# A change to a kernel

A Trainium2 kernel in raw Bass. Each change is traced through the code before it is run; then its result is given, and at the end why.

## The inputs

From the reference program:

~~~python
kernel_name = 'mk_vit_tower_postln_d1_tok_img768_r4_c46509'
~~~

The reference program's inputs, by name, type and shape:

~~~text
x: float32 [64, 3, 96, 96]
L0_tok_ln_gamma: float32 [3840]
L0_tok_ln_beta: float32 [3840]
L0_tok_W: float32 [192, 3840]
L0_tok_b: float32 [192]
L0_attn_Wq: float32 [192, 192]
L0_attn_bq: float32 [192]
L0_attn_Wk: float32 [192, 192]
L0_attn_bk: float32 [192]
L0_attn_Wv: float32 [192, 192]
L0_attn_bv: float32 [192]
L0_attn_rel_table: float32 [255, 192]
L0_attn_Wpk: float32 [192, 192]
L0_attn_bpk: float32 [192]
L0_attn_Wpq: float32 [192, 192]
L0_attn_bpq: float32 [192]
L0_attn_Wo: float32 [192, 192]
L0_attn_bo: float32 [192]
L0_ffn_g1: float32 [192]
L0_ffn_b1: float32 [192]
L0_ffn_g2: float32 [192]
L0_ffn_b2: float32 [192]
L0_ffn_Wr: float32 [192]
L0_ffn_br: float32 []
L0_ffn_Wq: float32 [192, 192]
L0_ffn_bq: float32 [192]
L0_ffn_Wk: float32 [192, 192]
L0_ffn_bk: float32 [192]
L0_ffn_Wv: float32 [192, 192]
L0_ffn_bv: float32 [192]
L0_ffn_Wo: float32 [192, 192]
L0_ffn_bo: float32 [192]
L0_ffn_Wm: float32 [192, 192]
L0_ffn_bm: float32 [192]
L0_ffn_W1: float32 [192, 768]
L0_ffn_bf1: float32 [768]
L0_ffn_W2: float32 [768, 192]
L0_ffn_bf2: float32 [192]
~~~

## The kernel

This version passes the check below. Parts that the changes do not touch are left out, as marked.

~~~python
from contextlib import ExitStack
import concourse.bass as bass
from concourse import mybir
F32 = mybir.dt.float32
ALU = mybir.AluOpType
ACT = mybir.ActivationFunctionType
AX = mybir.AxisListType
P = 128
B = 64
GRID = 6
T = GRID * GRID
D = 192
HALF = D // 2
H = 12
DH = D // H
FF = 4 * D
CH = 3
PATCH = 16
PDIM = PATCH * PATCH * 5 * CH
EPS = 1e-5
NT = B * T // P
TPR = NT // GRID
TOK = B * T
CHUNK = TPR * P
REL = 2 * T - 1
WIN = T + 1
NB = 12
NQ = NB // 2 + 1
ROW = CH * NQ * B
QW = NQ * B
GQ = 3
NR = 4
H3 = 3
GW = H3 * DH
OROWS = 64 + GW
HT_COLS = H * T
PAIRS = B // 2
NSEL = 5
SLOT = NSEL + 1
BIAS_ROWS = ["tok_b", "bv1", "bo1", "b1", "bm", "bo2", "bf2"]
COLS = ["bq1", "bk1", "bpk", "bpq", "bq2", "bk2", "g1", "b1", "g2", "b2", "bv2"]
WCH = 24
NMIX = 9
WRAW = WCH + 6
def build(nc, x, wtok, gam, bet, watt, wout, relt, wffn, w2, brow, col, bf1, br, cst, lower, out):
    with ExitStack() as ctx:
        def sb(name, shape):
            return ctx.enter_context(nc.sbuf_tensor(name, shape, F32))
        def sem(name):
            return ctx.enter_context(nc.semaphore(name))
# ... lines 51 to 59 left out
        bias = sb("bias", [P, len(BIAS_ROWS), D])
        cs = sb("cs", [P, 2 * P + 6 + 2 + 2 + 1 + T])
        colb = sb("colb", [HALF, 2 * len(COLS)])
        bf1s = sb("bf1s", [P, FF // P])
        brs = sb("brs", [P, 1])
        st = sb("st", [P, 128])
        ident = cs[:, 0:P]
        ident2 = cs[:, P:2 * P]
        hmask = cs[0:HALF, 2 * P:2 * P + 6]
        emask = cs[0:HALF, 2 * P + 6:2 * P + 8]
        sidem = cs[:, 2 * P + 8:2 * P + 10]
        imgc = cs[:, 2 * P + 10:2 * P + 11]
        rowc = cs[:, 2 * P + 11:2 * P + 11 + T]
        def brow_bc(name):
            return bias[:, BIAS_ROWS.index(name), :]
        def fcol(name, m):
            k = 2 * COLS.index(name) + m
            return colb[:, k:k + 1]
# ... lines 78 to 120 left out
        FFC = 5 * D + 1 + FF
# ... lines 122 to 170 left out
        idx = ctx.enter_context(nc.sbuf_tensor("idx", [P, 4], mybir.dt.uint32))
# ... lines 172 to 175 left out
        bank = ctx.enter_context(nc.psum_tensor("bank", [P, 8, 512], F32))
        vd = nc.dram_tensor("v_scratch", [TOK, D], F32, kind="Internal").ap()
        v2d = nc.dram_tensor("v2_scratch", [TOK, D], F32, kind="Internal").ap()
        nd = nc.dram_tensor("normed_scratch", [TOK, D], F32, kind="Internal").ap()
        sd = nc.dram_tensor("chosen_scratch", [TOK, D], F32, kind="Internal").ap()
        cd = nc.dram_tensor("c_scratch", [B, T, HT_COLS], F32, kind="Internal").ap()
# ... lines 182 to 238 left out
        s_inv = sem("probs_inv")
        s_nrm = sem("probs_ready")
        pt_ps = sem("probsT_ps")
        pt_sb = sem("probsT_ready")
# ... lines 243 to 315 left out
        XCH = [(0, 1), (1, 3), (3, 5), (5, 7), (7, 9), (9, 11), (11, 12)]
        xv = xs
        def window(i):
            return [(a, 2 * i - 1 + a) for a in range(4) if 0 <= 2 * i - 1 + a < NB]
        def load_x(eng, k):
            r0, r1 = XCH[k]
            for h in range(2):
                eng.dma_start(xs[64 * h:64 * h + 64, r0:r1, :, 1 - h:NQ - h, :],
                              x[64 * h:64 * h + 64, r0:r1, :, :, :]).then_inc(s_x[k], 16)
# ... lines 325 to 328 left out
            def load_w(k):
                sp.dma_start(wraw[:, 6 * k:6 * k + 6, :], wtok[:, 6 * k:6 * k + 6, :]).then_inc(s_w[k], 16)
# ... lines 331 to 353 left out
            def load_c(g):
                if g >= 2:
                    sp.wait_ge(s_sum, 2 * g - 2)
                for ib in range(2):
                    sp.dma_start(cring[64 * ib:64 * ib + T, g % 2, :, :],
                                 cd[4 * g + ib:4 * g + ib + 3:2, :, :].rearrange("n i c -> i n c")
                                 ).then_inc(c_in[g % 2], 16)
            def load_v(g):
                if g >= 2:
                    sp.wait_ge(o_ps, 2 * g - 2)
                if g == 0:
                    sp.wait_ge(pad_zero, 1)
                for r in range(H3):
                    sp.dma_start(vbd[T * r:T * r + T, g % 2, :, :].rearrange("p n (k c) -> p (n k) c", c=GW)[:, :, r * DH:(r + 1) * DH],
                                 vd.rearrange("(t b) (k c) -> t (b k) c", b=B, c=GW)[:, 16 * g:16 * g + 16, r * DH:(r + 1) * DH]
                                 ).then_inc(v_in[g % 2], 16)
# ... lines 370 to 393 left out
            def load_chosen(i):
                if i >= 4:
                    sp.wait_ge(h2_ready, TPR * (i - 3))
                sp.dma_start(scr[:, TPR * (i % 4):TPR * (i % 4) + TPR, :],
                             sd[i * CHUNK:(i + 1) * CHUNK, :].rearrange("(n p) o -> p n o", p=P)).then_inc(sc_in[i % 4], 16)
            sp.wait_ge(sc_out, 48)
            for i in range(4):
                load_chosen(i)
            for n in range(NT):
                if n in (0, TPR):
                    load_chosen(4 + n // TPR)
                sp.wait_ge(y_out, n + 1)
                sp.dma_start(out[:, 2 * n:2 * n + 2, :].rearrange("b t o -> t b o"), nat[:, n, :]).then_inc(s_out, 16)
            sp.wait_ge(s_out, 16 * NT)
        @block.tensor
        def _(pe):
            def tok_product(n, a, r, first, last):
                k = 0
                for s in range(2):
                    for c in range(CH):
                        q0 = 2 * (n % TPR) + s
                        pe.matmul(bank[:, n % (2 * TPR), 0:D + 1], xs[:, r, c, q0:q0 + 2, :], wg[:, a, s, c, :],
                                  start=(first and k == 0), stop=(last and k == 2 * CH - 1))
                        k += 1
            def tok_squares(i):
                pe.wait_ge(ss_ready, i + 1)
                for n in range(TPR * i, TPR * i + TPR):
                    pe.matmul(bank[:, n % (2 * TPR), D + 8:D + 9], ssum[:, i % 2, n % TPR * P:n % TPR * P + P], ones[:, 0:1],
                              start=True, stop=True).then_inc(tok_ps, 1)
            def tok_row(i):
                rows = window(i)
                for k in range(7):
                    if XCH[k][0] <= rows[-1][1] < XCH[k][1]:
                        pe.wait_ge(s_x[k], 32)
                if i == 0:
                    for a, r in rows:
                        pe.wait_ge(s_x[(r + 1) // 2], 32)
                        pe.wait_ge(wg_ready, {1: 4, 2: 6, 3: 7}[a])
                        for n in range(TPR):
                            tok_product(n, a, r, a == 1, a == 3)
                else:
                    pe.wait_ge(wg_ready, 8)
                    for n in range(TPR * i, TPR * i + TPR):
                        if n >= 2 * TPR:
                            pe.wait_ge(h_ready, n - 2 * TPR + 1)
                        for a, r in rows:
                            tok_product(n, a, r, (a, r) == rows[0], (a, r) == rows[-1])
                        if n == TPR + 1:
                            pe.wait_ge(red_ready, 2)
                            for k in range(2):
                                mm = pe.matmul(bank[:, 6, k * D:(k + 1) * D], ones[:, :], red[:, k, :], start=True, stop=True)
                            mm.then_inc(swcb_ps, 1)
                tok_squares(i)
            def h_turn(n):
                pe.wait_ge(h_ready, n + 1)
                if n >= 2:
                    pe.wait_ge(ht_ready, n - 1)
                for m in range(2):
                    mm = pe.transpose(bank[0:HALF, 6 + n % 2, m * P:(m + 1) * P],
                                      nat[:, n, m * HALF:(m + 1) * HALF], ident)
                mm.then_inc(htr_ps, 1)
            pe.wait_ge(ones_set, 1)
            pe.wait_ge(pads_left, 1)
            pe.wait_ge(pads_right, 1)
            for i in range(GRID):
                tok_row(i)
                if i == 1:
                    pe.wait_ge(s_cst, 16)
                    pe.wait_ge(swb_ready, 2)
                if i:
                    for n in range(TPR * (i - 1), TPR * i):
                        h_turn(n)
            for jj in range(TPR):
                h_turn(TPR * (GRID - 1) + jj)
            pe.wait_ge(s_wat, 32)
            pe.wait_ge(s_rel, 16)
            pe.wait_ge(h_ready, NT)
            for v in range(2):
                for m in range(2):
                    for kk in range(2):
                        mm = pe.matmul(bank[0:HALF, 0, (2 * v + m) * REL:(2 * v + m + 1) * REL],
                                       wat[:, 3 + v, kk, m * HALF:(m + 1) * HALF], relts[:, v, kk, :],
                                       start=(kk == 0), stop=(kk == 1))
            mm.then_inc(pk_ps, 1)
            pe.wait_ge(pk_sb, 1)
            for i in range(GRID):
                pe.wait_ge(ht_ready, TPR * (i + 1))
                for which in range(2):
                    for m in range(2):
                        u = 4 * i + 2 * which + m
                        if u >= 6:
                            o = u - 6
                            if o % 4 < 2:
                                pe.wait_ge(q_ready, 2 * (o // 4) + o % 4 + 1)
                            else:
                                pe.wait_ge(k_ready, 2 * (2 * (o // 4) + o % 4 - 2) + 2)
                        for kk in range(2):
                            mm = pe.matmul(bank[0:HALF, u % 6, 0:CHUNK], wat[:, which, kk, m * HALF:(m + 1) * HALF],
                                           ht[:, kk, i * CHUNK:(i + 1) * CHUNK], start=(kk == 0), stop=(kk == 1))
                        mm.then_inc(qk_ps, 1)
            pe.wait_ge(q_ready, 2 * GRID)
            pe.wait_ge(k_ready, 4 * GRID)
            pe.wait_ge(bd_ready, 4)
            for jp in range(T // 2):
                if jp >= 4:
                    pe.wait_ge(p2c_act, jp - 3)
                    pe.wait_ge(p2c_dve, jp - 3)
                dst = bank[:, jp % 4, 0:H * WIN].rearrange("p (g m e w) -> p g m e w", g=GQ, m=2, e=2)
                for m in range(2):
                    for e in range(2):
                        mm = pe.matmul(dst[:, :, m, e, :],
                                       ke[:, m, e, 2 * jp:2 * jp + 2, :].rearrange("p t b -> p (t b)"),
                                       bdt[:, 1, m, e:6:2, T - 2 - 2 * jp:T - 2 - 2 * jp + WIN],
                                       start=True, stop=True)
                mm.then_inc(p2c_ps, 1)
            for ip in range(T // 2):
                u = ip + T // 2
                if ip < 4:
                    pe.wait_ge(p2c_act, u - 3)
                    pe.wait_ge(p2c_dve, u - 3)
                else:
                    pe.wait_ge(c_ready, 2 * (ip - 3))
                dst = bank[:, u % 4, 0:H * WIN].rearrange("p (g m e w) -> p g m e w", g=GQ, m=2, e=2)
                for m in range(2):
                    mm = pe.matmul(dst[:, :, m, :, :],
                                   qt[:, m, 2 * ip:2 * ip + 2, :].rearrange("p t b -> p (t b)"),
                                   bdt[:, 0, m, :, T - 2 - 2 * ip:T - 2 - 2 * ip + WIN].rearrange("p (g e) w -> p g e w", e=2),
                                   start=True, stop=True)
                mm.then_inc(c2p_ps, 1)
            for n in range(NT):
                if n >= 2:
                    pe.wait_ge(vz_ready, n - 1)
                for kk in range(2):
                    mm = pe.matmul(bank[:, 6 + n % 2, 0:D], ht[:, kk, n * P:(n + 1) * P], wat[:, 2, kk, :],
                                   start=(kk == 0), stop=(kk == 1))
                mm.then_inc(v_ps, 1)
            def scores(n):
                if n >= 2:
                    pe.wait_ge(s_sum, n - 1)
                for m in range(2):
                    for ib in range(2):
                        for g in range(GQ):
                            mm = pe.matmul(bank[64 * ib:64 * ib + T, GQ * (n % 2) + g, m * 2 * T:(m + 1) * 2 * T],
                                           qt[32 * g:32 * g + 32, m, :, 2 * n + ib],
                                           ke[32 * g:32 * g + 32, m, :, :, 2 * n + ib], start=True, stop=True)
                mm.then_inc(s_ps, 1)
            def turn(n):
                pe.wait_ge(s_nrm, n + 1)
                if n:
                    pe.wait_ge(pt_sb, n)
                for k in range(4):
                    mm = pe.transpose(bank[0:H3 * T, 6, k * P:(k + 1) * P],
                                      sring[:, n % NR, k * H3 * T:(k + 1) * H3 * T], ident)
                mm.then_inc(pt_ps, 1)
            def blend(n):
                pe.wait_ge(pt_sb, n + 1)
                pe.wait_ge(v_in[n // 2 % 2], 48 * (n // 4 + 1))
                if n:
                    pe.wait_ge(o_sb, n)
                for ib in range(2):
                    for k in range(4):
                        r0, m = 64 * (k % 2), k // 2
                        mm = pe.matmul(bank[r0:r0 + GW, 7, (2 * m + ib) * T:(2 * m + ib + 1) * T],
                                       vbd[:, n // 2 % 2, 2 * (n % 2) + ib, k * GW:(k + 1) * GW],
                                       ptr[:, n % 2, k, 64 * ib:64 * ib + T], start=True, stop=True)
                mm.then_inc(o_ps, 1)
            def keep_clock(products):
                for _ in range(products):
                    pe.matmul(bank[:, 6, 0:2 * P], ident, cs[:, 0:2 * P], start=True, stop=True)
            pe.wait_ge(vz_ready, NT)
            keep_clock(8)
            pe.wait_ge(sbank_zero, 2)
            pe.wait_ge(c_ready, T)
            for n in range(PAIRS + 4):
                if n < PAIRS:
                    scores(n)
                if n < 3:
                    keep_clock((2, 5, 5)[n])
                if n == 3:
                    pe.wait_ge(pad_zero, 2)
                if 0 <= n - 3 < PAIRS:
                    turn(n - 3)
                if n >= 4:
                    blend(n - 4)
            def wo(i):
                for n in range(TPR * i, TPR * i + TPR):
                    if n >= 2:
                        pe.wait_ge(r_ready, n - 1)
                    for m in range(2):
                        mm = pe.matmul(bank[:, n % 2, 0:D], ot[:, m, 2 * n:2 * n + 2, :].rearrange("p t b -> p (t b)"),
                                       wos[:, m, :], start=(m == 0), stop=(m == 1))
                    mm.then_inc(wo_ps, 1)
            def n_turn(i):
                if i >= 2:
                    pe.wait_ge(nt_ready, 2 * (i - 1))
                for n in range(TPR * i, TPR * i + TPR):
                    pe.wait_ge(n_ready, n + 1)
                    for m in range(2):
                        mm = pe.transpose(bank[0:HALF, 4 + 2 * (i % 2) + m, n % TPR * P:n % TPR * P + P],
                                          norm[:, n, m * HALF:(m + 1) * HALF], ident)
                mm.then_inc(n_ps, 1)
            def v2_row(i):
                pe.wait_ge(nt_ready, 2 * (i + 1))
                for n in range(TPR * i, TPR * i + TPR):
                    if n >= 2:
                        pe.wait_ge(v2_ready, n - 1)
                    for kk in range(2):
                        mm = pe.matmul(bank[:, 2 + n % 2, 0:D + 1], nt_[:, kk, n * P:(n + 1) * P], wf[:, kk, WV:WV + D + 1],
                                       start=(kk == 0), stop=(kk == 1))
                    mm.then_inc(v2_ps, 1)
            pe.wait_ge(o_sb, PAIRS)
            for i in range(GRID + 3):
                if i < GRID:
                    wo(i)
                if 2 <= i < GRID + 2:
                    n_turn(i - 2)
                if i >= 3:
                    if i == 3:
                        pe.wait_ge(s_wf, 32)
                    v2_row(i - 3)
            for i in range(GRID):
                if i == 1:
                    pe.wait_ge(zz_ready, 1)
                    pe.matmul(bank[:, 6, 0:T], ident2, zz[:, :, :].rearrange("p e n -> p (e n)"),
                              start=True, stop=True).then_inc(z_ps, 1)
                for m in range(2):
                    u = 2 * i + m
                    if u >= 2:
                        pe.wait_ge(k2_ready, u - 1)
                    else:
                        pe.wait_ge(r_ready, NT)
                    for kk in range(2):
                        mm = pe.matmul(bank[0:HALF, u % 2, 0:CHUNK], wf[:, kk, WK + m * HALF:WK + (m + 1) * HALF],
                                       nt_[:, kk, i * CHUNK:(i + 1) * CHUNK], start=(kk == 0), stop=(kk == 1))
                    mm.then_inc(k2_ps, 1)
            def mix(n):
                if n == NMIX:
                    pe.wait_ge(pm_ready, 1)
                    pe.wait_ge(as_ready, 3)
                if n >= 2:
                    pe.wait_ge(x2_ready, n - 1)
                else:
                    pe.wait_ge(v2_ready, NT)
                for kk in range(2):
                    mm = pe.matmul(bank[:, 2 + n % 2, 0:D], nt_[:, kk, n * P:(n + 1) * P], wf[:, kk, WM:WM + D],
                                   start=(kk == 0), stop=(kk == 1))
                mm.then_inc(x2_ps, 1)
            for n in range(NMIX):
                mix(n)
            pe.wait_ge(oh_ready, 2)
            for m in range(2):
                pe.matmul(bank[0:HALF, 4 + m, SLOT * B:(SLOT + 1) * B], brow_bc("b1")[:, m * HALF:(m + 1) * HALF], wdiag,
                          start=True, stop=True)
            for m in range(2):
                for n in range(NT):
                    mm = pe.matmul(bank[0:HALF, 4 + m, NSEL * B:SLOT * B], norm[:, n, m * HALF:(m + 1) * HALF], pwd[:, n, :],
                                   start=(n == 0), stop=(n == NT - 1))
            pe.wait_ge(g_in, 48)
            for k in range(3):
                rows = P if k < 2 else B
                for m in range(2):
                    mm = pe.transpose(bank[0:HALF, 4 + m, k * P:k * P + rows], gsb[0:rows, k, m * HALF:(m + 1) * HALF],
                                      ident[0:rows, 0:rows])
            mm.then_inc(gt_ps, 1)
            pe.wait_ge(z_exp, 1)
            pe.wait_ge(g_ready, 2)
            for m in range(2):
                for kk in range(2):
                    mm = pe.matmul(bank[0:HALF, 6 + m, 0:NSEL * B], wf[:, kk, WQ + m * HALF:WQ + (m + 1) * HALF],
                                   gt[:, kk, 0:NSEL, :].rearrange("p s b -> p (s b)"), start=(kk == 0), stop=(kk == 1))
                mm.then_inc(q2_ps, 1)
            pe.wait_ge(x2_ready, NMIX)
            pe.wait_ge(pg_ready, 1)
            for kk in range(2):
                mm = pe.matmul(bank[:, 3, 0:D], gt[:, kk, NSEL:NSEL + 2, :].rearrange("p s b -> p (s b)"),
                               wf[:, kk, WM:WM + D], start=(kk == 0), stop=(kk == 1))
            mm.then_inc(pm_ps, 1)
            pe.wait_ge(qe_ready, 7)
            pe.wait_ge(k2_ready, 2 * GRID)
            for n in range(PAIRS):
                for ib in range(2):
                    for m in range(2):
                        q0 = 32 * (2 * ib + m)
                        mm = pe.matmul(bank[q0:q0 + 32, n // 12, n % 12 * T:n % 12 * T + T], qe[:, m, 2 * n + ib, :],
                                       kt[:, m, :, 2 * n + ib], start=True, stop=True)
                if n % 12 == 11 or n == PAIRS - 1:
                    mm.then_inc(l2_ps, 1)
            def turn2(k):
                pe.wait_ge(l2_ready, 2 * (k // 3 + 1))
                if k >= 2:
                    pe.wait_ge(t2_ready, k - 1)
                for n in range(4):
                    mm = pe.transpose(bank[0:W2X, 4 + k % 2, n * P:(n + 1) * P], s2x[:, 4 * k + n, :], ident)
                mm.then_inc(t2_ps, 1)
            def context(k):
                pe.wait_ge(t2_ready, k + 1)
                if k >= 2:
                    pe.wait_ge(c2_ready, 2 * (k - 1))
                for n in range(4):
                    for m in range(2):
                        c0 = (8 * m + 2 * n) * 32
                        mm = pe.matmul(bank[0:HALF, 6 + k % 2, c0:c0 + 64].rearrange("p (e c) -> p e c", e=2),
                                       vj[:, 4 * k + n, m * HALF:(m + 1) * HALF],
                                       pt2[:, k % 2, n, :].rearrange("p (e m c) -> p e m c", e=2, m=2)[:, :, m, :],
                                       start=True, stop=True)
                mm.then_inc(c2_ps, 1)
            pe.wait_ge(vj_in, 32)
            pe.wait_ge(q2_sb, 2)
            for k in range(PAIRS // 4 + 1):
                if k < PAIRS // 4:
                    turn2(k)
                if k:
                    context(k - 1)
            pe.wait_ge(ctx_ready, 2)
            pe.wait_ge(pm_ready, 1)
            for k in range(3):
                rows = P if k < 2 else B
                for m in range(2):
# ... lines 712 to 716 left out
            def n2_turn(i):
                if i:
                    pe.wait_ge(n2t_ready, 2 * i)
                for n in range(TPR * i, TPR * i + TPR):
                    pe.wait_ge(n2_ready, n + 1)
                    for m in range(2):
                        mm = pe.transpose(bank[0:HALF, 2 + m, n % TPR * P:n % TPR * P + P],
                                          mrg[:, 2 + i % 2, n % TPR, m * HALF:(m + 1) * HALF], ident)
                mm.then_inc(n2_ps, 1)
            def ffn1(i):
                pe.wait_ge(n2t_ready, 2 * (i + 1))
                for k in range(FF // P):
                    u = 6 * i + k
                    if u >= 2:
                        pe.wait_ge(f1_ready, u - 1)
                    for kk in range(2):
                        mm = pe.matmul(bank[:, 4 + u % 2, 0:CHUNK], wf[:, kk, W1 + k * P:W1 + (k + 1) * P],
                                       nt_[:, kk, i * CHUNK:(i + 1) * CHUNK], start=(kk == 0), stop=(kk == 1))
                    mm.then_inc(f1_ps, 1)
            def ffn2(n):
                i, j = n // TPR, n % TPR
                pe.wait_ge(f1_ready, 6 * (i + 1))
                if n >= 2:
                    pe.wait_ge(y_ready, n - 1)
                for k in range(FF // P):
                    mm = pe.matmul(bank[:, 6 + n % 2, 0:D], hid[:, i % 3, k, j * P:(j + 1) * P], w2s[:, k, :],
                                   start=(k == 0), stop=(k == FF // P - 1))
                mm.then_inc(f2_ps, 1)
# ... lines 745 to 760 left out
            def gained(k):
                dve.wait_ge(s_w[k], 16)
                scale = gams[:, 6 * k:6 * k + 6].unsqueeze(2).to_broadcast([P, 6, D])
                dst = wgf[:, 6 * k:6 * k + 6, 0:D] if k < 4 else wgc.rearrange("p a c o -> p (a c) o")
                return dve.tensor_tensor(dst, wraw[:, 6 * k:6 * k + 6, :], scale, ALU.mult)
            def centre_in(a):
                s0, s1 = wg[64:128, 1 + a, 0, :, 0:D], wg[0:64, 1 + a, 1, :, 0:D]
                dve.tensor_tensor(s0, s0, wgc[64:128, a, :, :], ALU.add).then_inc(wg_ready, 1)
                dve.tensor_tensor(s1, s1, wgc[0:64, a, :, :], ALU.add).then_inc(wg_ready, 1)
# ... lines 770 to 778 left out
            def channel_sum(r):
                dve.wait_ge(sq_ready, r + 1)
                dve.tensor_reduce(rsq[:, r % 6, :], sq[:, r % 2, :, :].rearrange("p c q -> p q c"), AX.X,
                                  ALU.add).then_inc(rsq_ready, 1)
            def window_squares(i):
                dve.wait_ge(eu_ready, i + 1)
                if i >= 2:
                    dve.wait_ge(tok_ps, TPR * (i - 1))
                dve.scalar_tensor_tensor(side1, esum[i % 2], sidem[:, 1:2], usum[i % 2], ALU.mult, ALU.add).then_inc(ss_part, 1)
                dve.scalar_tensor_tensor(esum[i % 2], esum[i % 2], sidem[:, 0:1], usum[i % 2], ALU.mult,
                                         ALU.add).then_inc(ss_part, 1)
                dve.wait_ge(ss_part, 2 * i + 2)
                dve.tensor_tensor(ssum[:, i % 2, :], side1[:, 0:CHUNK], esum[i % 2][:, B:B + CHUNK], ALU.add).then_inc(ss_ready, 1)
# ... lines 792 to 862 left out
            def win(u, par, flip):
                w = bank[64 * par:64 * par + 64, u % 4, 0:H * WIN].rearrange("p (h w) -> p h w", w=WIN)
                return w[:, :, 1 - par:1 - par + T]
# ... lines 866 to 888 left out
            def v3(t):
                return t.rearrange("p (h j) -> p h j", j=T)
            def total(n):
                dve.wait_ge(s_exp, n + 1)
                dve.tensor_reduce(rs[0:100, n % NR, :], v3(sring[0:100, n % NR, :]), AX.X, ALU.add).then_inc(s_tot, 1)
                dve.wait_ge(s_tot, n + 1)
                dve.reciprocal(rs[0:100, n % NR, :], rs[0:100, n % NR, :]).then_inc(s_inv, 1)
# ... lines 896 to 900 left out
                def by_group(t):
                    return t.rearrange("p g (m c) -> p g m c", m=2)
# ... lines 903 to 912 left out
            def step(ins):
                steps[0] += 1
                ins.then_inc(dve_step, 1)
            def settle():
                dve.wait_ge(dve_step, steps[0])
            def moments(k, i, src):
                for j in range(TPR):
                    step(dve.bn_stats(stats[:, j, :], src[:, TPR * i + j, :]))
                settle()
                for j in range(TPR):
                    step(dve.bn_aggr(lnb[:, k, TPR * i + j, 0:2], stats[:, j, :]))
                settle()
            def lnv(k, i, c):
                return lnb[:, k, TPR * i:TPR * i + TPR, c]
            def centre(k, dst, src, n, c=2):
                return dve.tensor_scalar(dst, src, lnb[:, k, n, 0:1], lnb[:, k, n, c:c + 1], ALU.subtract, ALU.mult)
            def resid(i):
                for n in range(TPR * i, TPR * i + TPR):
                    dve.wait_ge(wo_ps, n + 1)
                    dve.wait_ge(hb_ready, n + 1)
                    dve.tensor_tensor(nat[:, n, :], bank[:, n % 2, 0:D], nat[:, n, :], ALU.add).then_inc(r_ready, 1)
                dve.wait_ge(r_ready, TPR * (i + 1))
                moments(0, i, nat)
                dve.tensor_scalar(lnv(0, i, 2), lnv(0, i, 1), EPS, None, ALU.add).then_inc(ln_var, 1)
                dve.tensor_scalar(lnv(0, i, 3), lnv(0, i, 1), 1.0 + EPS, EPS * EPS, ALU.mult, ALU.add).then_inc(ln_var, 1)
            def n_norm(i):
                dve.wait_ge(ln_rstd, i + 1)
                for n in range(TPR * i, TPR * i + TPR):
                    centre(0, norm[:, n, :], nat[:, n, :], n, 3).then_inc(n_ready, 1)
                dve.scalar_tensor_tensor(nb1[:, TPR * i:TPR * i + TPR], lnv(0, i, 0), -1.0, lnv(0, i, 2), ALU.mult,
                                         ALU.mult).then_inc(nb_ready, 1)
# ... lines 944 to 1006 left out
            dve.tensor_copy(gt[:, :, SLOT, :], gt[:, :, NSEL, :]).then_inc(pg_ready, 1)
            dve.wait_ge(q2_sb, 2)
            for k in range(6):
                dve.tensor_scalar(qe[:, :, :, NSEL * k:NSEL * k + NSEL].rearrange("p m b s -> p m s b"), qs[:, :, :, :],
                                  hmask[:, k:k + 1], None, ALU.mult).then_inc(qe_ready, 1)
            dve.wait_ge(pm_ps, 1)
            dve.tensor_copy(pm, bank[:, 3, 0:D]).then_inc(pm_ready, 1)
            for k in range(3):
                n0, n1 = 12 * k, min(12 * k + 12, PAIRS)
                raw = bank[:, k, 0:(n1 - n0) * T].rearrange("p (n j) -> p n j", j=T)
                dve.wait_ge(l2_ps, k + 1)
                step(dve.tensor_reduce(mx2[:, 0, n0:n1], raw, AX.X, ALU.max))
                settle()
                dve.tensor_tensor(s2[:, n0:n1, :], raw, mx2[:, 0, n0:n1].unsqueeze(2).to_broadcast([P, n1 - n0, T]),
                                  ALU.subtract).then_inc(l2_cent, 1)
            for k in range(3):
                n0, n1 = 12 * k, min(12 * k + 12, PAIRS)
                dve.wait_ge(l2_exp, k + 1)
                step(dve.tensor_reduce(mx2[:, 1, n0:n1], s2[:, n0:n1, :], AX.X, ALU.add))
                settle()
                step(dve.reciprocal(mx2[:, 1, n0:n1], mx2[:, 1, n0:n1]))
                settle()
                if k == 0:
                    dve.wait_ge(sx_zero, 1)
                for ib in range(2):
                    p0, p1 = 64 * ib, 64 * ib + 64
                    dve.tensor_tensor(s2x[p0:p1, n0:n1, p0:p0 + T], s2[p0:p1, n0:n1, :],
                                      mx2[p0:p1, 1, n0:n1].unsqueeze(2).to_broadcast([64, n1 - n0, T]),
                                      ALU.mult).then_inc(l2_ready, 1)
            for k in range(PAIRS // 4):
                dve.wait_ge(c2_ps, k + 1)
                step(dve.tensor_tensor(otmp[:, k % 2, :, :].rearrange("p n (h s) -> p n h s", s=NSEL),
                                       bank[0:HALF, 6 + k % 2, :].rearrange("p (n c) -> p n c", c=32)[:, :, 0:30].rearrange("p n (h s) -> p n h s", s=NSEL),
                                       hmask.unsqueeze(1).unsqueeze(3).to_broadcast([HALF, 16, 6, NSEL]), ALU.mult))
                settle()
                for m in range(2):
                    ins = dve.tensor_reduce(o2t[:, m, :, 8 * k:8 * k + 8].rearrange("p s b -> p b s"),
                                            otmp[:, k % 2, 8 * m:8 * m + 8, :].rearrange("p n (h s) -> p n s h", s=NSEL),
                                            AX.X, ALU.add)
                    ins.then_inc(c2_ready, 1)
            dve.wait_ge(c2_ready, PAIRS // 2)
            for m in range(2):
                o = o2t[:, m, :, :].rearrange("p s b -> p (s b)")
                dve.tensor_scalar(o, o, fcol("bv2", m), None, ALU.add).then_inc(ctx_ready, 1)
            for k in range(3):
                rows = P if k < 2 else B
                dve.wait_ge(as_ps, k + 1)
                dve.tensor_tensor(asel[0:rows, k, :], bank[0:rows, 3 + k, 0:D], brow_bc("bo2")[0:rows, :], ALU.add).then_inc(as_ready, 1)
            def merged(i):
                tiles = range(TPR * i, TPR * i + TPR)
                dve.wait_ge(mb_ready, TPR * (i + 1))
                dve.wait_ge(h1_ready, TPR * (i + 1))
                for n in tiles:
                    step(dve.scalar_tensor_tensor(mrg[:, 0, n % TPR, :], pm, own[:, 0, n:n + 1], mixed[:, n, :], ALU.mult, ALU.add))
                settle()
                for n in tiles:
                    step(dve.scalar_tensor_tensor(mrg[:, 1, n % TPR, :], mrg[:, 0, n % TPR, :], own[:, 1, n:n + 1], nat[:, n, :],
                                                  ALU.mult, ALU.add))
                settle()
                dve.wait_ge(sc_in[i % 4], 16 * (i // 4 + 1))
                for n in tiles:
                    dve.tensor_tensor(norm[:, n, :], scr[:, n % 12, :], mrg[:, 1, n % TPR, :], ALU.add).then_inc(h2_ready, 1)
                dve.wait_ge(h2_ready, TPR * (i + 1))
                moments(1, i, norm)
                dve.tensor_scalar(lnv(1, i, 2), lnv(1, i, 1), EPS, None, ALU.add).then_inc(ln2_var, 1)
            def n2_norm(i):
                dve.wait_ge(ln2_rstd, i + 1)
                if i >= 2:
                    dve.wait_ge(n2_ps, i - 1)
                for n in range(TPR * i, TPR * i + TPR):
                    centre(1, mrg[:, 2 + i % 2, n % TPR, :], norm[:, n, :], n).then_inc(n2_ready, 1)
            def final(i):
                for n in range(TPR * i, TPR * i + TPR):
                    dve.wait_ge(f2_ps, n + 1)
                    dve.wait_ge(res_ready, n + 1)
                    dve.tensor_tensor(nat[:, n, :], bank[:, 6 + n % 2, 0:D], nat[:, n, :], ALU.add).then_inc(y_ready, 1)
                dve.wait_ge(y_ready, TPR * (i + 1))
                moments(2, i, nat)
                dve.tensor_scalar(lnv(2, i, 2), lnv(2, i, 1), EPS, None, ALU.add).then_inc(ln3_var, 1)
            def out_norm(i):
                dve.wait_ge(ln3_rstd, i + 1)
                for n in range(TPR * i, TPR * i + TPR):
                    centre(2, nat[:, n, :], nat[:, n, :], n).then_inc(y_out, 1)
            for i in range(GRID + 2):
                if i < GRID:
                    merged(i)
                    n2_norm(i)
                if i >= 2:
                    final(i - 2)
                    out_norm(i - 2)
        @block.scalar
        def _(act):
            for k in range(2):
                load_x(act, k)
            act.dma_start(cs[:, :], cst).then_inc(s_cst, 16)
            act.wait_ge(pads_left, 1)
            act.wait_ge(pads_right, 1)
            def squares(r):
                act.wait_ge(s_x[(r + 1) // 2], 32)
                if r >= 2:
                    act.wait_ge(rsq_ready, r - 1)
                act.activation(sq[:, r % 2, :, :].rearrange("p c q -> p (c q)"),
                               xs[:, r, :, :, :].rearrange("p c q b -> p (c q b)"), ACT.Square).then_inc(sq_ready, 1)
            for r in range(3):
                squares(r)
            for i in range(GRID + 1):
                for r in (2 * i + 3, 2 * i + 4):
                    if r < NB:
                        squares(r)
                if i:
                    for n in range(TPR * (i - 1), TPR * i):
                        act.wait_ge(htr_ps, n + 1)
                        act.copy(ht[:, :, n * P:(n + 1) * P],
                                 bank[0:HALF, 6 + n % 2, 0:2 * P].rearrange("p (m c) -> p m c", m=2)).then_inc(ht_ready, 1)
            for i in range(GRID):
                for m in range(2):
                    act.wait_ge(qk_ps, 4 * i + 1 + m)
                    act.activation(qt[:, m, GRID * i:GRID * i + GRID, :],
                                   bank[0:HALF, (4 * i + m) % 6, 0:CHUNK].rearrange("p (t b) -> p t b", b=B),
                                   ACT.Identity, bias=colb[:, m:m + 1]).then_inc(q_ready, 1)
            for jp in range(T // 2):
                act.wait_ge(p2c_ps, jp + 1)
                w = bank[0:64, jp % 4, 0:H * WIN].rearrange("p (h w) -> p h w", w=WIN)
                act.copy(cmat[:, :, :, 2 * jp].rearrange("p i h -> p h i"), w[:, :, 1:1 + T]).then_inc(p2c_act, 1)
            for i in range(GRID):
                act.wait_ge(vz_ready, TPR * (i + 1))
                act.dma_start(vd[i * CHUNK:(i + 1) * CHUNK, :].rearrange("(n p) o -> p n o", p=P),
                              vn[:, TPR * (i % 3):TPR * (i % 3) + TPR, :]).then_inc(vz_out[i % 3], 16)
            def pt_copy(n):
                act.wait_ge(pt_ps, n + 1)
                if n >= 2:
                    act.wait_ge(o_ps, n - 1)
                act.copy(ptr[0:H3 * T, n % 2, :, :], bank[0:H3 * T, 6, :].rearrange("p (k c) -> p k c", k=4)[:, :, 0:100]).then_inc(pt_sb, 1)
            def o_copy(n):
                act.wait_ge(o_ps, n + 1)
                act.copy(ot[:, :, :, 2 * n:2 * n + 2].rearrange("p m t b -> p m b t"),
                         bank[0:OROWS, 7, 0:4 * T].rearrange("p (m b t) -> p m b t", m=2, b=2)).then_inc(o_sb, 1)
            act.wait_ge(v_ps, NT)
            act.wait_ge(pad_zero, 1)
            for n in range(PAIRS + 4):
                if n < PAIRS:
                    act.wait_ge(s_sub, n + 1)
                    act.activation(sring[0:100, n % NR, :], sring[0:100, n % NR, :], ACT.Exp,
                                   scale=float((3 * DH) ** -0.5)).then_inc(s_exp, 1)
                if 0 <= n - 3 < PAIRS:
                    pt_copy(n - 3)
                if n >= 4:
                    o_copy(n - 4)
            def router_exp():
                act.wait_ge(z_ps, 1)
                act.wait_ge(nbr_ready, 1)
                act.activation(rt[:, :], bank[:, 6, 0:T], ACT.Exp, scale=-1.0, bias=nbr[:, :]).then_inc(z_exp, 1)
            def turned(i, ps_ready, sb_ready, b, gain, shift):
                act.wait_ge(ps_ready, i + 1)
                for m in range(2):
                    act.activation(nt_[:, m, i * CHUNK:(i + 1) * CHUNK], bank[0:HALF, b + m, 0:CHUNK], ACT.Identity,
                                   scale=fcol(gain, m), bias=fcol(shift, m)).then_inc(sb_ready, 1)
            for i in range(GRID):
                turned(i, n_ps, nt_ready, 4 + 2 * (i % 2), "g1", "b1")
                act.wait_ge(nb_ready, i + 1)
                for n in range(TPR * i, TPR * i + TPR):
                    act.activation(nat[:, n, :], nat[:, n, :], ACT.Identity, scale=lnb[:, 0, n, 2:3],
                                   bias=nb1[:, n:n + 1]).then_inc(h1_ready, 1)
                for n in range(TPR * i, TPR * i + TPR):
                    act.wait_ge(v2_ps, n + 1)
                    act.copy(v2s[:, n, :], bank[:, 2 + n % 2, 0:D + 1]).then_inc(v2_ready, 1)
            for u in range(2 * GRID):
                i, m = u // 2, u % 2
                act.wait_ge(k2_ps, u + 1)
                act.activation(ktf[:, m, i * CHUNK:(i + 1) * CHUNK], bank[0:HALF, u % 2, 0:CHUNK], ACT.Identity,
                               bias=fcol("bk2", m)).then_inc(k2_ready, 1)
                if u == 3:
                    router_exp()
            def mix_out(n):
                act.wait_ge(x2_ps, n + 1)
                act.copy(mixed[:, n, :], bank[:, 2 + n % 2, 0:D]).then_inc(x2_ready, 1)
            for n in range(NMIX):
                mix_out(n)
            for m in range(2):
                act.wait_ge(q2_ps, m + 1)
                act.activation(qs[:, m, :, :].rearrange("p s b -> p (s b)"), bank[0:HALF, 6 + m, 0:NSEL * B], ACT.Identity,
                               bias=fcol("bq2", m)).then_inc(q2_sb, 1)
            for k in range(3):
                n0, n1 = 12 * k, min(12 * k + 12, PAIRS)
                act.wait_ge(l2_cent, k + 1)
                act.activation(s2[:, n0:n1, :], s2[:, n0:n1, :], ACT.Exp, scale=float(DH ** -0.5)).then_inc(l2_exp, 1)
            for k in range(PAIRS // 4):
                act.wait_ge(t2_ps, k + 1)
                if k >= 2:
                    act.wait_ge(c2_ps, k - 1)
                act.copy(pt2[:, k % 2, :, :].rearrange("p n c -> p (n c)"), bank[0:W2X, 4 + k % 2, :]).then_inc(t2_ready, 1)
            for n in range(NMIX, NT):
                mix_out(n)
            for i in range(GRID):
                turned(i, n2_ps, n2t_ready, 2, "g2", "b2")
                for k in range(FF // P):
                    u = 6 * i + k
                    act.wait_ge(f1_ps, u + 1)
                    act.activation(hid[:, i % 3, k, :], bank[:, 4 + u % 2, 0:CHUNK], ACT.Gelu,
                                   bias=bf1s[:, k:k + 1]).then_inc(f1_ready, 1)
        @block.gpsimd
        def _(pool):
            def rstd_tok(i):
                pool.wait_ge(tvar, i + 1)
                pool.tensor_tensor(rst[:, :], st[:, 3 * TPR:4 * TPR], nhalf[:, 0:TPR], ALU.pow).then_inc(trstd, 1)
            pool.memset(ones[:, :], 1.0).then_inc(ones_set, 1)
            pool.memset(nhalf[:, :], -0.5).then_inc(nhalf_set, 1)
            pool.wait_ge(ones_set, 1)
            pool.wait_ge(nhalf_set, 1)
            pool.memset(xs[64:128, :, :, NQ - 1, :].rearrange("p r c b -> p (r c) b"), 0.0).then_inc(pads_right, 1)
            pool.wait_ge(pads_right, 1)
            def beta_w():
                pool.wait_ge(wg_ready, 8)
                pool.wait_ge(wc_ready, 4)
                pool.wait_ge(s_gb, 32)
                pool.tensor_tensor(wraw, wraw, bets[:, :].unsqueeze(2).to_broadcast([P, WRAW, D]), ALU.mult).then_inc(wb_ready, 1)
            for i in range(GRID):
                pool.wait_ge(rsq_ready, min(2 * i + 3, NB))
                if i >= 2:
                    pool.wait_ge(ss_ready, i - 1)
                pool.tensor_tensor(esum[i % 2], rsq[:, 2 * i % 6, :], rsq[:, (2 * i + 1) % 6, :], ALU.add).then_inc(esum_set, 1)
                outer = [r for r in (2 * i - 1, 2 * i + 2) if 0 <= r < NB]
                if len(outer) == 2:
                    pool.tensor_tensor(usum[i % 2], rsq[:, outer[0] % 6, :], rsq[:, outer[1] % 6, :], ALU.add).then_inc(esum_set, 1)
                    pool.wait_ge(esum_set, 2 * i + 1)
                    pool.tensor_tensor(usum[i % 2], usum[i % 2], esum[i % 2], ALU.add).then_inc(eu_ready, 1)
                else:
                    pool.wait_ge(esum_set, max(2 * i, 1))
                    pool.tensor_tensor(usum[i % 2], rsq[:, outer[0] % 6, :], esum[i % 2], ALU.add).then_inc(eu_ready, 1)
                if i == 0:
                    beta_w()
                else:
                    rstd_tok(i - 1)
            rstd_tok(GRID - 1)
            for n in range(NT):
                pool.wait_ge(htr_ps, n + 1)
                pool.tensor_tensor(nat[:, n, :], nat[:, n, :], brow_bc("bo1"), ALU.add).then_inc(hb_ready, 1)
            for n in range(PAIRS + 1):
                if n < PAIRS:
                    pool.wait_ge(s_max, n + 1)
                    sv = sring[0:100, n % NR, :].rearrange("p (h j) -> p h j", j=T)
                    pool.tensor_tensor(sv, sv, mx[0:100, n % NR, :].unsqueeze(2).to_broadcast([100, H, T]),
                                       ALU.subtract).then_inc(s_sub, 1)
                if n:
                    k = n - 1
                    pool.wait_ge(s_inv, k + 1)
                    sv = sring[0:100, k % NR, :].rearrange("p (h j) -> p h j", j=T)
                    pool.tensor_tensor(sv, sv, rs[0:100, k % NR, :].unsqueeze(2).to_broadcast([100, H, T]),
                                       ALU.mult).then_inc(s_nrm, 1)
            def rstd(k, i, var_ready, rstd_ready):
                pool.wait_ge(var_ready, i + 1)
                pool.tensor_tensor(lnb[:, k, TPR * i:TPR * i + TPR, 2], lnb[:, k, TPR * i:TPR * i + TPR, 2], nhalf[:, 0:TPR],
                                   ALU.pow).then_inc(rstd_ready, 1)
            for i in range(GRID):
                pool.wait_ge(ln_var, 2 * (i + 1))
                v = lnb[:, 0, TPR * i:TPR * i + TPR, 2:4]
                pool.tensor_tensor(v, v, nhalf[:, :].rearrange("p (n c) -> p n c", c=2), ALU.pow).then_inc(ln_rstd, 1)
            pool.wait_ge(ln_rstd, GRID)
            pool.memset(vj[32:64, :, :], 0.0).then_inc(vj_zero, 1)
            pool.wait_ge(v2_out, 16 * GRID)
            pool.wait_ge(zz_ready, 1)
            pool.wait_ge(vj_zero, 1)
            pool.memset(s2x, 0.0).then_inc(sx_zero, 1)
            pool.wait_ge(nd_out, 16 * GRID)
            pool.wait_ge(idx_ready, 1)
            for k in range(3):
                rows = P if k < 2 else B
                pool.indirect_dma_start(gsb[0:rows, k, :], None, nd, bass.IndirectOffsetOnAxis(ap=idx[0:rows, k:k + 1], axis=0)
                                        ).then_inc(g_in, 16)
            def shift_mix(n):
                pool.wait_ge(x2_ready, n + 1)
                pool.tensor_tensor(mixed[:, n, :], mixed[:, n, :], brow_bc("bm"), ALU.add).then_inc(mb_ready, 1)
            for n in range(NMIX):
                shift_mix(n)
            for k in range(3):
                rows = P if k < 2 else B
                pool.wait_ge(as_ready, k + 1)
                pool.indirect_dma_start(sd, bass.IndirectOffsetOnAxis(ap=idx[0:rows, k:k + 1], axis=0), asel[0:rows, k, :], None
                                        ).then_inc(sc_out, 16)
            for n in range(NMIX, NT):
                shift_mix(n)
            def residual(n):
                pool.wait_ge(h2_ready, n + 1)
                pool.tensor_tensor(nat[:, n, :], nat[:, n, :], norm[:, n, :], ALU.add).then_inc(res_part, 1)
                pool.wait_ge(res_part, n + 1)
                pool.tensor_tensor(nat[:, n, :], nat[:, n, :], brow_bc("bf2"), ALU.add).then_inc(res_ready, 1)
            for i in range(GRID + 2):
                if i < GRID:
# ... lines 1295 to 1300 left out
def kernel(**a):
# ... lines 1302 to 1320 left out
    def split(w):
        return w.reshape(2, HALF, -1).transpose(1, 0, 2)
    A, F = "L0_attn_", "L0_ffn_"
# ... lines 1324 to 1361 left out
    for name, v in arrays.items():
        feed[f"in_{name}"] = np.ascontiguousarray(v)
        args.append(nc.dram_tensor(f"in_{name}", feed[f"in_{name}"].shape, F32, kind="ExternalInput").ap())
    args.append(nc.dram_tensor("out_0", (B, T, D), F32, kind="ExternalOutput").ap())
# ... lines 1366 to 1369 left out
~~~

## The check

Each version is built for the chip and then run in the instruction-level simulator with its race detector on. The run must end, and the outputs must be finite and agree with the reference within bounds. A version can fail by a data race, a semaphore race, a deadlock, NaN or inf, wrong values, a read of memory that it has not written, or a refusal by the build. The simulator fills memory that was never written with NaN and refuses most reads of bytes that still belong to an earlier tile.

## Change 1, to the kernel above

~~~diff
--- before.py
+++ after.py
@@ -568,7 +568,9 @@
                 if n < PAIRS:
                     scores(n)
                 if n < 3:
-                    keep_clock((2, 5, 5)[n])
+                    keep_clock((4, 5, 5)[n])
+                elif n < PAIRS:
+                    keep_clock(1)
                 if n == 3:
                     pe.wait_ge(pad_zero, 2)
                 if 0 <= n - 3 < PAIRS:
~~~

### Trace

1. The diff has one hunk, in the `pe` loop `for n in range(PAIRS + 4)`. At n = 0 the count of `keep_clock` products rises from 2 to 4. A new branch `elif n < PAIRS: keep_clock(1)` adds one product at n = 3..31. Each product writes `bank[:, 6, 0:2 * P]`, that is bank 6, all 128 partitions, columns 0 to 255, reading `ident` and `cs[:, 0:2 * P]`. No semaphore is touched.

2. Who else uses bank 6 in this loop? `turn(n)` writes `bank[0:H3 * T, 6, k * P:(k + 1) * P]` for k = 0..3, which is partitions 0..107 and columns 0..511. `pt_copy(n)` on `act` reads `bank[0:H3 * T, 6, :]` after `act.wait_ge(pt_ps, n + 1)` and increments `pt_sb`. Scores use banks GQ*(n%2)+g = 0..5, and blend uses bank 7.

3. Order on `pe` per trip: `scores(n)`, `keep_clock`, (at n = 3 the `pad_zero` wait), `turn(n-3)`, then `blend(n-4)`. The waits that protect bank 6 are inside `turn`: `if n: pe.wait_ge(pt_sb, n)`. This comes after the new product in the same trip.

4. Trips n = 0, 1, 2: no turn has been issued yet. The products at n = 0 go to bank 6 after `pe.wait_ge(vz_ready, NT)`, as the earlier `keep_clock(8)` does. Vz work on banks 6 and 7 has been read by then, since `vz_ready` is at NT = 18. Two more are written by the same engine in order; nothing reads bank 6 meanwhile. This part closes.

5. Trip n = 3: `scores(3)` waits `s_sum >= 2`, then one product goes to bank 6, then `turn(0)`. Turn 0 has not been issued before that product, so no reader exists. TensorE matmuls start and complete in program order, so the transposes overwrite columns 0..255 afterwards. Closed for n = 3.

6. Trip n = 4: before it, trip 3 issued `turn(0)` with `pt_ps` to 1. In trip 4 comes `scores(4)`, waiting `s_sum >= 3`; then the new product into bank 6 columns 0..255. Does anything order it after `pt_copy(0)`? The last waits on `pe` up to here: `pad_zero >= 2`, `s_nrm >= 1` (turn 0), `s_sum >= 3`. `pt_sb >= 1` is first awaited in `turn(1)` and in `blend(0)`, both after the new product.

7. Could `s_sum >= 3` imply `pt_copy(0)` is done? `s_sum` is used to release score banks and `cring` slots; its increment is in left-out DVE lines. `act` order: trip n does Exp(n), then `pt_copy(n-3)`. So `pt_copy(0)` follows Exp(3) on `act`, and Exp(3) needs `s_sub >= 4`, from `s_max >= 4` on the pool, which follows the sum of pair 3. `s_sum >= 3` covers pairs 0, 1 and 2 only, which precede Exp(3). To imply `pt_copy(0)`, DVE would have to wait on `pt_sb` or a later product before sum 2; sum of pair 2 is an early step and must precede `scores(4)`. A ring wait for `sring` slot n % 4 first bites at pair 4, with slot 0 again, so it is not available at `s_sum >= 3`. So no order.

8. Middle trip n = 16: `turn(12)` was issued in trip 15, followed by `blend(11)` waiting `pt_sb >= 12`, which covers pt_copy(11) only. The product in trip 16 comes after `scores(16)` with `s_sum >= 15`. `pt_copy(12)` needs `pt_sb` 13. If DVE's write of pair 16 into `sring` slot 0 waits on `pt_ps` or similar for pair 12, that concerns `s_sum` 17, past the 15 awaited. The pair with index 14 would use a slot freed by pair 10. Still unordered.

9. Last trip with a product, n = 31: `turn(27)` issued in trip 30, `s_sum >= 30`, `pt_sb` known to 27. `pt_copy(27)` would be the 28th. Same gap. Trips 32..35 add nothing.

10. Consequence: `pe` writes columns 0..255 of partitions 0..127, while `act` reads partitions 0..107 of the same bank. The write may also land before the read, giving identity values in `ptr`. The Trainium skill's PSUM page says two engines on the same bank and quadrant at once raise `PSUM_COLLISION`, and that a semaphore must guard by bank. Operands are legal: 256 fp32 columns fit a bank.

11. Weighing: the write after read on bank 6 has no ordering from trip 4 on, on every schedule in terms of dependencies. The race detector sees it irrespective of timing, ahead of any value comparison. There is no new wait and so no deadlock. The forecast is a data race on PSUM bank 6 between the added product and `pt_copy`.

Verdict before the run: it fails with a data race (chance of passing: 4 in 100).

### Result

The version failed with a data race.

~~~text
PsumBankConflict: PSUM bank conflict (core 0): Activation READ(bank) and the earlier PE WRITE(bank) both use PSUM bank 6, partitions 0-31, and nothing orders them: the earlier instruction is PE instruction #740 and engine Activation is only synchronized with PE instructions through #727.
Prior Instruction I-1229 :  PE Matmult out=[dt.float32@bank_set+3072:[[4096, 128], [1, 256]]] in=[dt.float32@cs_set:[[303, 128], [1, 256]], dt.float32@cs_set:[[303, 128], [1, 128]]] start_tensor_calc=True stop_tensor_calc=True tile_size=(128, 128) tile_position=(0, 0) 
Current Instruction I-4516 : ACT TensorCopy wait:S[probsT_ps]>=1 out=[dt.float32@arena_ring_set:[[2736, 108], [1, 400]]] in=[dt.float32@bank_set+3072:[[4096, 108], [128, 4], [1, 100]]]  update:S[probsT_ready]++1
~~~

## Trying a fix

Step 6 found this: PE #740 is trip 4's added `keep_clock(1)` product on bank 6, and the Activation read is `pt_copy(0)`, waiting `probsT_ps` >= 1, synchronized with PE only through #727. The repair must put each such product after `pt_copy(n - 4)`, through `pt_sb`.

~~~diff
--- before.py
+++ after.py
@@ -571,4 +571,6 @@
                     keep_clock((4, 5, 5)[n])
                 elif n < PAIRS:
+                    if n > 3:
+                        pe.wait_ge(pt_sb, n - 3)
                     keep_clock(1)
                 if n == 3:
~~~

From trip 4 on, `pt_sb` >= n - 3 means that `pt_copy(n - 4)` has read bank 6, and the next copy waits for `turn(n - 3)`, issued after the product. Deadlock is the new risk, but `turn(n - 3)` already waits for the same count, `scores(n)` still precedes it, and `pt_copy(n - 4)` needs only `blend(n - 6)`. The next increment of `pt_sb` cannot precede the wait. A fault hidden in a later trip is unlikely. Chance of passing: 95 in 100.

The patched version passed the check.

The run confirms that `pt_sb` at n - 3 orders the added products. The patched version was not run on a chip. It cures the fault and keeps all added products. It gives up the overlap of the product with `pt_copy(n - 4)`; `turn(n - 3)` already waited for that count. No other printed place needs mending. "needs only `blend(n - 6)`" is false: that copy also needs `turn(n - 4)` and follows Exp(n - 1) on `act`.

## Why change 1 failed

The rule that decides the case comes from the message: two engines' accesses to one PSUM bank in one quadrant must be ordered. The Trainium skill's PSUM page agrees, by bank and quadrant. Before the change, all filler products came before `turn(0)`, and each later `turn` waited on `pt_sb` before it wrote bank 6. A chip could be harmed too: the page says a collision can return wrong reads. That is not run.

The trace in hindsight. The forecast was right, by the right cause. Step 6 decided it. Steps 7 and 8 rest partly on the left-out DVE lines that raise `s_sum`, and on a supposed ring wait for `sring`. The result settles the doubt for trip 4. Trips 16 and 31 were not reported in the failing run, so their gaps are likely, not shown. The patched version keeps their products behind the new wait and passed. The message lists the PE write as the earlier access and the read as the later one, the case step 10 gives as the write landing before the read.

To carry over. When filler matmuls into a scratch PSUM bank are extended into loop trips where that bank carries live data, check that each filler product is ordered after the read of the live data and before the next write of it. A wait on the reader's release semaphore gives the first order only to products that come after the wait.
